# A change to a kernel

A Trainium2 kernel in raw Bass. Each change is traced through the code before it is run; then its result is given, and at the end why.

## The inputs

From the reference program:

~~~python
kernel_name = 'mk_seq_preln_d2_jaxref_r8_cc8c81'
~~~

The reference program's inputs, by name, type and shape:

~~~text
L0_attn_x: float32 [8, 512, 128]
L0_attn_qkv_w: float32 [128, 384]
L0_attn_qkv_b: float32 [384]
L0_attn_qn_scale: float32 [8]
L0_attn_qn_bias: float32 [8]
L0_attn_kn_scale: float32 [8]
L0_attn_kn_bias: float32 [8]
L0_attn_ttt_gate: float32 [128, 512]
L0_attn_ttt_val: float32 [128, 512]
L0_attn_ttt_proj: float32 [512, 128]
L0_attn_proj_w: float32 [128, 128]
L0_attn_proj_b: float32 [128]
L0_ffn_centroids: float32 [8, 128]
L0_ffn_ln_g: float32 [8, 128]
L0_ffn_ln_b: float32 [8, 128]
L0_ffn_w1: float32 [8, 512, 128]
L0_ffn_b1: float32 [8, 512]
L0_ffn_w2: float32 [8, 128, 512]
L0_ffn_b2: float32 [8, 128]
L1_attn_Wq: float32 [8, 8]
L1_attn_Wk: float32 [8, 8]
L1_attn_Wv: float32 [8, 8]
L1_ffn_integration_weight: float32 [128]
L1_ffn_mu: float32 [128]
L1_ffn_router_w1: float32 [128, 32]
L1_ffn_router_b1: float32 [32]
L1_ffn_router_w2: float32 [32, 8]
L1_ffn_router_b2: float32 [8]
L1_ffn_halt_w1: float32 [128, 32]
L1_ffn_halt_b1: float32 [32]
L1_ffn_halt_w2: float32 [32, 1]
L1_ffn_halt_b2: float32 [1]
L1_ffn_expert_w1: float32 [8, 256, 64]
L1_ffn_expert_b1: float32 [8, 64]
L1_ffn_expert_w2: float32 [8, 64, 384]
L1_ffn_expert_b2: float32 [8, 384]
L1_ffn_shared_w1: float32 [256, 64]
L1_ffn_shared_b1: float32 [64]
L1_ffn_shared_w2: float32 [64, 384]
L1_ffn_shared_b2: float32 [384]
L1_ffn_shared_weight: float32 []
L1_ffn_refine_w1: float32 [128, 256]
L1_ffn_refine_b1: float32 [256]
L1_ffn_refine_w2: float32 [256, 128]
L1_ffn_refine_b2: float32 [128]
~~~

## The kernel

This version passes the check below. Parts that the changes do not touch are left out, as marked.

~~~python
from contextlib import ExitStack
import concourse.bass as bass
import numpy as np
from concourse import mybir
FP32 = mybir.dt.float32
BF16 = mybir.dt.bfloat16
F32R = mybir.dt.float32r
I32 = mybir.dt.int32
U32 = mybir.dt.uint32
ALU = mybir.AluOpType
ACT = mybir.ActivationFunctionType
AXX = mybir.AxisListType.X
P = 128
SEQS, SEQ = 8, 512
TOKENS = SEQS * SEQ
TILES = TOKENS // P
# ... lines 17 to 42 left out
def constant_columns():
    row = np.arange(P)[:, None]
    col = np.arange(P)[None, :]
    sel = np.zeros((P, 2 * PAIRS, P))
# ... lines 47 to 71 left out
    for name, a in parts.items():
        a = np.asarray(a, np.float32)
        cols[name] = (at, at + a.shape[1])
        at += a.shape[1]
# ... lines 76 to 78 left out
    def __init__(self, eng, sem, base=0):
        self.eng, self.sem, self.base, self.n = eng, sem, base, 0
# ... lines 81 to 103 left out
class Core:
# ... lines 105 to 107 left out
    def sb(self, ctx, name, shape, dt=FP32):
        return ctx.enter_context(self.nc.sbuf_tensor(name, shape, dt))
    def sem(self, name):
        self.sems.append(self.nc.alloc_semaphore(name=name))
        return self.sems[-1]
# ... lines 113 to 120 left out
def spread(ap, n=P):
    return row(ap).to_broadcast([n, ap.shape[0]])
# ... lines 123 to 125 left out
def load_phase(k):
# ... lines 127 to 129 left out
    with nc.Block() as block:
# ... lines 131 to 137 left out
        def _(dve):
            dve.memset(k.act_scratch[:, :], 1.0)
            dve.memset(k.zeros[:, :], 0.0).then_inc(ready, 1)
# ... lines 141 to 148 left out
def statistics_phase(k, name, mean, rstd, st, src=None):
# ... lines 150 to 152 left out
    n = mean.shape[1]
# ... lines 154 to 409 left out
def gradient_phase(k, name):
    nc = k.nc
    m = {n: k.sem(f"{name}_{n}") for n in (
# ... lines 413 to 415 left out
        "dgate_added", "table_ready")}
    G_BANK, V_BANK, HT_BANK, R_BANK, DH_BANK, PROJ_BANK, VAL_BANK, GATE_BANK = k.bank
    LAST = TILES - 1
    with ExitStack() as ctx:
        def sb(n, shape, dt=FP32):
            return k.sb(ctx, f"{name}_{n}", shape, dt)
        def two(n, shape, dt=FP32):
            return [sb(f"{n}{a}", shape, dt) for a in range(2)]
# ... lines 424 to 443 left out
        with nc.Block() as block:
# ... lines 445 to 463 left out
            def _(pe):
# ... lines 465 to 512 left out
                for b in (PROJ_BANK, VAL_BANK, GATE_BANK):
                    nc.tensor.matmul(b[:, :], k.zeros[:, 0:P], k.zeros[:, :], start=True, stop=False)
# ... lines 515 to 523 left out
            def _(act):
# ... lines 525 to 545 left out
                nc.scalar.activation(k.act_scratch[:, 1:2], k.act_scratch[:, 0:1], ACT.Sqrt).then_inc(m["table_ready"], 1)
                act.wait_ge(m["table_ready"], 1)
# ... lines 548 to 610 left out
def muon_phase(k, name, next_table):
# ... lines 612 to 618 left out
    m = {n: k.sem(f"{name}_{n}") for n in (
# ... lines 620 to 622 left out
        "step_done", "updated", "I_ready", "table_ready")}
    with ExitStack() as ctx:
# ... lines 625 to 639 left out
        with nc.Block() as block:
# ... lines 641 to 718 left out
            def _(act):
# ... lines 720 to 745 left out
                nc.scalar.activation(k.act_scratch[:, 1:2], k.act_scratch[:, 0:1], next_table).then_inc(m["table_ready"], 1)
                act.wait_ge(m["table_ready"], 1)
# ... lines 748 to 813 left out
def query_phase(k, clear):
# ... lines 815 to 820 left out
    with ExitStack() as ctx:
# ... lines 822 to 831 left out
        with nc.Block() as block:
            @block.sync
            def _(sp):
                sp.dma_start(pw[:, :], d["L0_attn_proj_w"]).then_inc(loaded, 16)
                sp.dma_start(pb[:, :], spread(d["L0_attn_proj_b"])).then_inc(loaded, 16)
                for to in clear:
                    n = to.shape[1] // 2 if to.shape[1] > P else P
                    cells = to.rearrange("(p a) (b c) -> p (a b) c", p=P, c=n)
                    sp.dma_start(cells, k.zeros[:, 0:2 * n].bitcast(FP32).unsqueeze(1).to_broadcast([P, cells.shape[1], n])
# ... lines 841 to 1015 left out
                nc.tensor.matmul(k.bank[4][:, 0:TILES * E], k.c("before"), flat, start=True, stop=True)
# ... lines 1017 to 1060 left out
def sort_phase(k, f):
    nc, d = k.nc, k.dram
    w_loaded, bias_loaded, lnb_ready = k.sem("experts_loaded"), k.sem("b_loaded"), k.sem("lnb_spread")
    scattered, sorted_loaded = k.sem("xl_scattered"), k.sem("sorted_loaded")
# ... lines 1065 to 1068 left out
    with ExitStack() as ctx:
# ... lines 1070 to 1072 left out
        with nc.Block() as block:
            @block.sync
            def _(sp):
# ... lines 1076 to 1082 left out
                sp.wait_ge(scattered, 16 * TILES)
# ... lines 1084 to 1088 left out
            def _(pool):
                for t in range(TILES):
                    pool.indirect_dma_start(out=f.sorted_in, out_offset=bass.IndirectOffsetOnAxis(ap=f.pos[:, t:t + 1], axis=0),
                                            in_=f.xl[:, t, :], in_offset=None).then_inc(scattered, 16)
# ... lines 1093 to 1134 left out
def experts_phase(k, f):
# ... lines 1136 to 1143 left out
    with ExitStack() as ctx:
# ... lines 1145 to 1169 left out
        with nc.Block() as block:
# ... lines 1171 to 1179 left out
            def _(pool):
# ... lines 1181 to 1185 left out
                for t in range(TILES):
                    pool.indirect_dma_start(out=fetched[:, t, :], out_offset=None, in_=f.sorted_out,
                                            in_offset=bass.IndirectOffsetOnAxis(ap=f.pos[:, t:t + 1], axis=0)
# ... lines 1189 to 1421 left out
def route_phase(k, g):
# ... lines 1423 to 1425 left out
    hid_done, hid_ready, log_done, log_copied = k.sem("r_hid_done"), k.sem("r_hid_ready"), k.sem("log_done"), k.sem("log_copied")
# ... lines 1427 to 1437 left out
    with ExitStack() as ctx:
        be = k.sb(ctx, "expert_bias", [E, BIAS])
# ... lines 1440 to 1479 left out
        with nc.Block() as block:
# ... lines 1481 to 1537 left out
            def _(pool):
                @pairs(pool)
                def _(i, a):
# ... lines 1541 to 1544 left out
                    nc.gpsimd.tensor_tensor(tiles_of(g.stage, t)[:, :, 0:P], xc[:, :, :], per_token(k.rstd, t), ALU.mult
# ... lines 1546 to 1563 left out
                xs = g.stage[:, :, P + META:ROW]
                c.link(nc.gpsimd.tensor_tensor(xs, xs, g.rb2[:, :].unsqueeze(1).to_broadcast([P, TILES, P]), ALU.add))
            @block.tensor
            def _(pe):
                pe.wait_ge(loaded, 80)
                def logits(t):
                    pe.wait_ge(hid_ready, t + 1)
# ... lines 1571 to 1575 left out
                for t in range(CHUNKS):
# ... lines 1577 to 1579 left out
                    for j in range(CT):
                        last = nc.tensor.transpose(k.bank[0][:, j * P:(j + 1) * P], g.stage[:, t * CT + j, 0:P], k.ident)
# ... lines 1582 to 1585 left out
                    nc.tensor.matmul(k.bank[1][0:RH, :], w1[:, :], xT[a][:, :], start=True, stop=True
                                     ).then_inc(hid_done, 1)
# ... lines 1588 to 1590 left out
                nc.tensor.matmul(k.bank[4][:, 0:TILES * E], k.c("before"), flat, start=True, stop=True)
# ... lines 1592 to 1594 left out
            def _(act):
# ... lines 1596 to 1598 left out
                def _(i, a):
                    t = i * 2 + a
                    act.wait_ge(xT_done, t + 1)
                    wait(act, hid_done, t - 1)
                    nc.scalar.copy(xT[a][:, :], k.bank[0][:, :]).then_inc(xT_copied, 1)
                    act.wait_ge(hid_done, t + 1)
                    wait(act, log_done, t)
                    nc.scalar.activation(hid[:, :], k.bank[1][0:RH, :], ACT.Gelu, bias=b1[:, 0:1]).then_inc(hid_ready, 1)
# ... lines 1607 to 1610 left out
            def _(dve):
# ... lines 1612 to 1616 left out
                nc.vector.memset(g.stage[:, :, P:P + META], 0.0).then_inc(order, 1)
# ... lines 1618 to 1622 left out
                def _(i):
                    dve.wait_ge(xf_ready, i + 1)
                    xs = tiles_of(g.stage, i)
# ... lines 1626 to 1652 left out
                c.mark(nc.vector.tensor_tensor(ex[:, 0, :], rk[:, 0, :], rk[:, 1, :], ALU.max))
                c.mark(nc.vector.tensor_tensor(ex[:, 1, :], rk[:, 0, :], rk[:, 1, :], ALU.min))
                c.link(nc.vector.tensor_tensor(one[:, :], best[:, 0, :], best[:, 1, :], ALU.add))
                c.mark(nc.vector.tensor_scalar(ex[:, :, :], ex[:, :, :], -1.0, float(E), ALU.mult, ALU.add))
                c.link(nc.vector.reciprocal(one[:, :], one[:, :]))
                c.link(nc.vector.tensor_scalar(bit2[:, :, :], ex[:, :, :], 4.0, None, ALU.is_ge))
                c.link(nc.vector.scalar_tensor_tensor(out=ex[:, :, :], in0=bit2[:, :, :], scalar=-4.0, in1=ex[:, :, :],
                                                      op0=ALU.mult, op1=ALU.add))
                c.link(nc.vector.tensor_scalar(bit1[:, :, :], ex[:, :, :], 2.0, None, ALU.is_ge))
                c.mark(nc.vector.scalar_tensor_tensor(out=pair[:, :, :], in0=bit2[:, :, :], scalar=2.0, in1=bit1[:, :, :],
                                                      op0=ALU.mult, op1=ALU.add))
                c.link(nc.vector.scalar_tensor_tensor(out=low[:, :, :], in0=bit1[:, :, :], scalar=-2.0, in1=ex[:, :, :],
                                                      op0=ALU.mult, op1=ALU.add))
                c.mark(nc.vector.tensor_tensor(same[:, :], pair[:, 0, :], pair[:, 1, :], ALU.is_equal))
                c.mark(nc.vector.tensor_scalar(alt[:, :], pair[:, 0, :], -0.5, 2.5, ALU.mult, ALU.add))
                c.link(nc.vector.tensor_tensor(bit1[:, :, :], bit1[:, :, :], low[:, :, :], ALU.subtract))
                c.mark(mul(nc, alt[:, :], alt[:, :], pair[:, 0, :]))
                c.link(mul(nc, bit1[:, :, :], bit1[:, :, :], same[:, :].unsqueeze(1).to_broadcast([P, 2, TILES])))
                c.mark(nc.vector.scalar_tensor_tensor(out=cls[:, :], in0=pair[:, 1, :], scalar=-1.0, in1=alt[:, :],
                                                      op0=ALU.add, op1=ALU.add))
                c.link(nc.vector.tensor_tensor(low[:, :, :], low[:, :, :], bit1[:, :, :], ALU.add))
                c.link(nc.vector.scalar_tensor_tensor(out=alt[:, :], in0=bit2[:, 0, :], scalar=6.0, in1=cls[:, :],
                                                      op0=ALU.add, op1=ALU.subtract))
                c.link(mul(nc, alt[:, :], alt[:, :], same[:, :]))
                c.link(nc.vector.tensor_tensor(cls[:, :], cls[:, :], alt[:, :], ALU.add))
                c.link(nc.vector.tensor_scalar(cls[:, :], cls[:, :], -1.0, float(E), ALU.mult, ALU.add))
                nc.vector.tensor_tensor(oh[:, :, :], over_e(cls[:, :]), rank8, ALU.is_equal).then_inc(oh_ready, 1)
                c.mark(nc.vector.tensor_scalar(inv[:, :, :], low[:, :, :], -1.0, 1.0, ALU.mult, ALU.add))
                dve.wait_ge(sw_ready, 1)
                c.link(nc.vector.tensor_scalar(sw[:, 1:2], sw[:, 0:1], -1.0, 1.0, ALU.mult, ALU.add))
                c.link(nc.vector.tensor_scalar(one[:, :], one[:, :], sw[:, 1:2], None, ALU.mult))
                c.mark(nc.vector.tensor_scalar(g.weight[:, 2, :], k.c("ones")[:, 0:SORTED], sw[:, 0:1], None, ALU.mult))
                for s in range(2):
                    c.mark(mul(nc, wgt[:, s, :], sel[:, 0, :], best[:, s, :]))
                for s in range(2):
                    c.mark(mul(nc, bit2[:, s, :], sel[:, 1, :], best[:, 1 - s, :]))
                    at = P + 6 * s
                    c.mark(nc.vector.tensor_copy(g.stage[:, :, at:at + 3], inv[:, s, :].unsqueeze(2).to_broadcast([P, TILES, 3])))
                    c.mark(nc.vector.tensor_copy(g.stage[:, :, at + 3:at + 6], low[:, s, :].unsqueeze(2).to_broadcast([P, TILES, 3])))
                c.link(nc.vector.tensor_copy(g.stage[:, :, P + KINDS + 2], k.c("token")))
                c.link(nc.vector.tensor_tensor(wgt[:, :, :], wgt[:, :, :], bit2[:, :, :], ALU.add))
                for s in range(2):
                    c.mark(mul(nc, g.stage[:, :, P + KINDS + s], wgt[:, s, :], one[:, :]))
                dve.wait_ge(count_done, 1)
                tot_ps = k.bank[5][:, 0:TILES * E].rearrange("p (t e) -> p e t", e=E)
                pre_ps = k.bank[4][:, 0:TILES * E].rearrange("p (t e) -> p t e", e=E)
                c.link(nc.vector.tensor_copy(total[:, :, :], tot_ps))
                def flat(t):
                    return t[:, :, :].rearrange("p e t -> p (e t)")
                c.link(nc.vector.tensor_tensor_scan(flat(incl), k.c("starts"), flat(total), 0.0, ALU.mult, ALU.add))
                c.mark(nc.vector.tensor_tensor(total[:, :, :], incl[:, :, :], total[:, :, :], ALU.subtract))
                c.link(nc.vector.tensor_tensor(cmp[:, :, :], incl[:, :, TILES - 1:TILES].to_broadcast([P, E, TILES]),
                                               k.c("tilestart").unsqueeze(1).to_broadcast([P, E, TILES]), ALU.is_gt))
                c.link(nc.vector.tensor_reduce(ntile[:, :], cmp[:, :, :], AXX, ALU.add))
                c.link(nc.vector.tensor_tensor_scan(ends[:, :], k.c("ones")[:, 0:E], ntile[:, :], 0.0, ALU.mult, ALU.add))
                c.link(nc.vector.tensor_tensor(firsts[:, :], ends[:, :], ntile[:, :], ALU.subtract))
                c.link(nc.vector.tensor_scalar(firsts[:, :], firsts[:, :], float(P), None, ALU.mult))
                c.link(nc.vector.tensor_tensor(total[:, :, :], total[:, :, :],
                                               firsts[:, :].unsqueeze(2).to_broadcast([P, E, TILES]), ALU.add))
                c.link(nc.vector.tensor_tensor(key[:, :, :], pre_ps, total[:, :, :].rearrange("p e t -> p t e"), ALU.add))
                c.link(mul(nc, key[:, :, :], key[:, :, :], oh[:, :, :]))
                c.link(nc.vector.tensor_reduce(pos[:, :], key[:, :, :], AXX, ALU.add))
                c.link(nc.vector.tensor_copy(g.pos[:, :], pos[:, :]))
                slots = k.c("slot").unsqueeze(2).to_broadcast([P, SORTED, E - 1])
                c.link(nc.vector.tensor_tensor(scmp[:, :, 0:E - 1], slots,
                                               ends[:, 0:E - 1].unsqueeze(1).to_broadcast([P, SORTED, E - 1]), ALU.is_ge))
                c.link(nc.vector.tensor_reduce(scls[:, :], scmp[:, :, 0:E - 1], AXX, ALU.add))
                c.link(nc.vector.tensor_scalar(scls[:, :], scls[:, :], -1.0, float(E), ALU.mult, ALU.add))
                c.link(nc.vector.tensor_tensor(scmp[:, :, :], scls[:, :].unsqueeze(2).to_broadcast([P, SORTED, E]),
                                               k.c("rank8").unsqueeze(1).to_broadcast([P, SORTED, E]), ALU.is_equal))
                for s in range(2):
                    c.link(mul(nc, sgrp[:, :, :], scmp[:, :, :],
                               k.c(f"group{s}").unsqueeze(1).to_broadcast([P, SORTED, E])))
                    c.link(nc.vector.tensor_reduce(sg[:, :, s], sgrp[:, :, :], AXX, ALU.add))
                c.link(nc.vector.tensor_copy(g.group[:, :, :], sg[:, :, :]))
                dve.wait_ge(xr_ready, CHUNKS)
def dynamics_phase(k, g, out):
    nc = k.nc
    ROUNDS = SORTED // (2 * CT)
    STEPS = [(it, u) for it in range(2) for u in range(2)]
# ... lines 1733 to 1738 stand in the diff
        "exp_ready", "ln_ready", "xm_ready", "vel_ready", "state_ready", "meta_ready", "order")}
    sorted_loaded = [k.sem(f"sorted_loaded{c}") for c in range(2 * ROUNDS)]
    xr_loaded = [k.sem(f"xr_loaded{u}") for u in range(2)]
    w1_loaded = [k.sem(f"w1_loaded{u}") for u in range(2)]
    stored = [k.sem(f"out_stored{u}") for u in range(2)]
    rows = out.rearrange("s t c -> (s t) c")
    z_use, h_use = {}, {}
    def use(table, *key):
        table[key] = len(table)
    def refined_in(i, n):
        return (i - 1, n) if n < 2 and i > 0 else None
    def behind(i, n):
        return (i, n - 1) if n else (i - 1, 3)
    def prepared_in(i, n):
        return (i + 1) * 2 + n - 2 if n >= 2 and i < LAST else None
    for c in range(2):
        use(z_use, "kind", c)
        use(z_use, "x", c)
    for i in range(ROUNDS):
        for n, (it, u) in enumerate(STEPS):
            use(h_use, i, n, 0)
            use(h_use, i, n, 1)
            if refined_in(i, n):
                use(h_use, "refine", i - 1, n, 0)
                use(h_use, "refine", i - 1, n, 1)
            use(h_use, i, n, 2)
            if refined_in(i, n):
                use(z_use, "refined", i - 1, n)
            if prepared_in(i, n) is not None:
                use(z_use, "kind", prepared_in(i, n))
                use(z_use, "x", prepared_in(i, n))
            if n in (1, 2):
                use(z_use, "vel", i, n - 1)
            if (i, n) != (0, 0):
                use(z_use, "state", *behind(i, n))
    for u in range(2):
        if u == 1:
            use(z_use, "state", LAST, 3)
        for j in range(2):
            use(h_use, "refine", LAST, u, j)
        use(z_use, "refined", LAST, u)
    def bank_of(h):
        return HB[h % 3]
    with ExitStack() as ctx:
        def two(n, shape, dt=FP32):
            return [k.sb(ctx, f"{n}{u}", shape, dt) for u in range(2)]
        kind = [two(f"kindT{r}", [META, SEQ], BF16) for r in range(2)]
        x0T, xr = g.spare[0:2], g.spare[2:4]
        xT, vT = two("stateT", [P, SEQ]), two("velT", [P, SEQ])
        state, vel = two("state", [P, SEQ]), two("vel", [P, SEQ])
        hp = two("expert_hidden", [P, 2, SEQ])
        hr = two("refine_hidden", [P, 2, SEQ])
        tt = two("tanh_a_g", [P, 2, 3, SEQ])
        bb = two("ctrl_b", [P, 3, SEQ])
        xm = two("x_minus_mu", [P, SEQ])
        th = two("halt", [P, CT])
        xx = two("result", [P, SEQ])
        L = k.sb(ctx, "softplus", [P, 3, SEQ])
        s1 = k.sb(ctx, "sum_v", [P, SEQ])
        s2 = k.sb(ctx, "sum_g", [P, SEQ])
        w1 = two("tile_w1", [P, CT, 2, 2 * P])
        idf = k.sb(ctx, "row_number_f", [P, SORTED])
        ids = k.sb(ctx, "row_number", [P, SORTED], I32)
        def tiles(t):
            return t.rearrange("p (t c) -> p t c", c=P)
        def chunk(c):
            return slice(c * CT, (c + 1) * CT)
        def state_in(i, u, it):
            return g.sorted[:, chunk(i * 2 + u), 0:P] if it == 0 else tiles(state[u][:, :])
        def first_column(it):
            return P if it == 0 else 0
        with nc.Block() as block:
            @block.sync
            def _(sp):
                def sorted_rows(c, cols):
                    return g.rows[c * SEQ:(c + 1) * SEQ, cols].rearrange("(t p) c -> p t c", p=P)
                def weights(c):
                    group = nc.values_load_multi_w_load_instructions(
                        g.group[0:1, c * CT:(c + 1) * CT, :].rearrange("p t s -> p (t s)"), [mybir.EngineType.SP],
                        min_val=0, max_val=E - 1,
                        skip_runtime_bounds_check_because="it picks one of eight constants between 0 and 7")[1]
                    for t in range(CT):
                        for s in range(2):
                            sp.dma_start(w1[c % 2][:, t, s, :], g.w1rows[:, bass.ds(group[t * 2 + s] * (2 * P), 2 * P)]
                                         ).then_inc(w1_loaded[c % 2], 16)
                def rows_to_add_to(i, u):
                    sp.dma_start(tiles(xr[u][:, :]), sorted_rows(i * 2 + u, slice(P + META, ROW))).then_inc(xr_loaded[u], 16)
                for u in range(2):
                    weights(u)
                sp.wait_ge(m["scattered"], 16 * TILES)
                for c in range(2 * ROUNDS):
                    sp.dma_start(g.sorted[:, chunk(c), :], sorted_rows(c, slice(0, P + META))).then_inc(sorted_loaded[c], 16)
                for u in range(2):
                    rows_to_add_to(0, u)
                for i in range(1, ROUNDS):
                    for u in range(2):
                        sp.wait_ge(m["hid_done"], h_use[i - 1, 2 + u, 1] + 1)
                        weights(i * 2 + u)
                    for u in range(2):
                        sp.wait_ge(m["z_read"], z_use["refined", i - 1, u] + 1)
                        rows_to_add_to(i, u)
                for u in range(2):
                    sp.wait_ge(stored[u], 16 * CT * ROUNDS)
            @block.gpsimd
            def _(pool):
                def spread_row(t):
                    return t[:, :].unsqueeze(1).to_broadcast([P, CT, P])
                def output(i, u):
                    c = i * 2 + u
                    pool.wait_ge(m["z_read"], z_use["refined", i, u] + 1)
                    pool.wait_ge(m["meta_ready"], 2 * (c + 1))
                    for t in range(CT):
                        pool.indirect_dma_start(out=rows, out_offset=bass.IndirectOffsetOnAxis(
                            ap=ids[:, c * CT + t:c * CT + t + 1], axis=0), in_=xx[u][:, t * P:(t + 1) * P], in_offset=None,
                            bounds_check=TOKENS - 1, oob_is_err=False).then_inc(stored[u], 16)
                for t in range(TILES):
                    pool.indirect_dma_start(out=g.rows, out_offset=bass.IndirectOffsetOnAxis(ap=g.pos[:, t:t + 1], axis=0),
                                            in_=g.stage[:, t, :], in_offset=None).then_inc(m["scattered"], 16)
                for i in range(ROUNDS):
                    for n, (it, u) in enumerate(STEPS):
                        o = i * 4 + n
                        if it == 0:
                            pool.wait_ge(sorted_loaded[i * 2 + u], 16)
                        wait(pool, m["state_ready"], o - 1)
                        nc.gpsimd.tensor_tensor(tiles(xm[u][:, :]), state_in(i, u, it), spread_row(g.mu), ALU.subtract
                                                ).then_inc(m["xm_ready"], 1)
                        if refined_in(i, n):
                            output(i - 1, n)
                output(LAST, 0)
                output(LAST, 1)
            @block.tensor
            def _(pe):
                def transposed(z, src, rows=P):
                    wait(pe, m["z_read"], z)
                    for j in range(CT):
                        last = nc.tensor.transpose(Z[0:rows, j * P:(j + 1) * P], src(j), k.ident)
                    last.then_inc(m["z_done"], 1)
                def kind_of(c):
                    pe.wait_ge(sorted_loaded[c], 16)
                    transposed(z_use["kind", c], lambda j: g.sorted[:, c * CT + j, P:P + META], META)
                def x_of(c):
                    transposed(z_use["x", c], lambda j: g.sorted[:, c * CT + j, 0:P])
                def block_of(t):
                    return lambda j: t[:, j * P:(j + 1) * P]
                def state_of(i, n):
                    pe.wait_ge(m["state_ready"], i * 4 + n + 1)
                    transposed(z_use["state", i, n], block_of(state[n % 2]))
                def groups_of(c):
                    return nc.values_load_multi_w_load_instructions(
                        g.group[0:1, c * CT:(c + 1) * CT, :].rearrange("p t s -> p (t s)"), [mybir.EngineType.PE],
                        min_val=0, max_val=E - 1,
                        skip_runtime_bounds_check_because="it picks one of eight constants between 0 and 7")[1]
                def refine_hidden(i, u, j):
                    h = h_use["refine", i, u, j]
                    wait(pe, m["hid_ready"], h - 2)
                    nc.tensor.matmul(bank_of(h)[:, :], g.rw1[:, j * P:(j + 1) * P], xT[u][:, :], start=True, stop=True
                                     ).then_inc(m["hid_done"], 1)
                def refined(i, u):
                    pe.wait_ge(m["hid_ready"], h_use["refine", i, u, 1] + 1)
                    wait(pe, m["z_read"], z_use["refined", i, u])
                    for t in range(CT):
                        for j in range(2):
                            last = nc.tensor.matmul(Z[:, t * P:(t + 1) * P], hr[u][:, j, t * P:(t + 1) * P],
                                                    g.rw2[:, j, :], start=j == 0, stop=j == 1)
                    last.then_inc(m["z_done"], 1)
                def step(i, n):
                    (it, u), o = STEPS[n], i * 4 + n
                    c, c0 = i * 2 + u, first_column(it)
                    kT = kind[i % 2][u]
                    group = groups_of(c)
                    if it == 0:
                        pe.wait_ge(m["z_read"], z_use["x", c] + 1)
                        moving = [x0T[u]]
                        pe.wait_ge(w1_loaded[u], 16 * 2 * CT * (i + 1))
                    else:
                        pe.wait_ge(m["z_read"], z_use["state", i, u] + 1)
                        moving = [xT[u], vT[u]]
                    def expert_hidden(s):
                        h = h_use[i, n, s]
                        hb = bank_of(h)
                        wait(pe, m["hid_ready"], h - 2)
                        for t in range(CT):
                            cols = slice(t * P, (t + 1) * P)
                            nc.tensor.matmul(hb[:, cols], g.b1flat[s][:, bass.ds(group[t * 2 + s] * P, P)], kT[0:KINDS, cols],
                                             start=True, stop=False)
                            for kt, x in enumerate(moving):
                                last = nc.tensor.matmul(hb[:, cols], w1[u][:, t, s, kt * P:(kt + 1) * P], x[:, cols],
                                                        start=False, stop=kt == len(moving) - 1)
                        last.then_inc(m["hid_done"], 1)
                    expert_hidden(0)
                    expert_hidden(1)
                    if refined_in(i, n):
                        pe.wait_ge(m["z_read"], z_use["state", i - 1, 2 + n] + 1)
                        refine_hidden(i - 1, n, 0)
                        refine_hidden(i - 1, n, 1)
                    h = h_use[i, n, 2]
                    wait(pe, m["hid_ready"], h - 2)
                    for kt, x in enumerate(moving):
                        last = nc.tensor.matmul(bank_of(h)[:, :], g.w1s[:, kt, :], x[:, :], start=kt == 0,
                                                stop=kt == len(moving) - 1)
                    last.then_inc(m["hid_done"], 1)
                    for t in range(CT):
                        cols = slice(t * P, (t + 1) * P)
                        for s in range(3):
                            x = t * 3 + s
                            cb = CB[x % 4]
                            wait(pe, m["ctrl_read"], o * SETS + x - 3)
                            if t == 0:
                                pe.wait_ge(m["hid_ready"], h_use[i, n, s] + 1)
                            if (t, s) == (CT - 1, 2) and o:
                                state_of(*behind(i, n))
                            if s == 2:
                                last = nc.tensor.matmul(cb[:, c0:CTRL + 1], g.hs[u][:, cols], g.w2s[:, c0:], start=True, stop=True)
                            else:
                                at = bass.ds(group[t * 2 + s] * CTRL + c0, CTRL - c0)
                                nc.tensor.matmul(cb[:, c0:CTRL], kT[0:KINDS, cols], g.b2flat[s][:, at], start=True, stop=False)
                                last = nc.tensor.matmul(cb[:, c0:CTRL], hp[u][:, s, cols], g.w2flat[:, at], start=False, stop=True)
                            last.then_inc(m["ctrl_done"], 1)
                        if t == 0 and refined_in(i, n):
                            refined(i - 1, n)
                        if t == 0 and prepared_in(i, n) is not None:
                            kind_of(prepared_in(i, n))
                        if t == 1 and prepared_in(i, n) is not None:
                            x_of(prepared_in(i, n))
# ... lines 1963 to 1971 stand in the diff
                for u in range(2):
                    if u == 1:
                        state_of(LAST, 3)
                    pe.wait_ge(m["z_read"], z_use["state", LAST, 2 + u] + 1)
                    for j in range(2):
                        refine_hidden(LAST, u, j)
                    refined(LAST, u)
            @block.scalar
            def _(act):
                def read_z(z, to, rows=P):
                    act.wait_ge(m["z_done"], z + 1)
                    nc.scalar.copy(to, Z[0:rows, :]).then_inc(m["z_read"], 1)
                def kind_of(c):
                    read_z(z_use["kind", c], kind[c // 2 % 2][c % 2][:, :], META)
                def x_of(c):
                    read_z(z_use["x", c], x0T[c % 2][:, :])
                def refine_gelu(i, u, j):
                    h = h_use["refine", i, u, j]
                    act.wait_ge(m["hid_done"], h + 1)
                    nc.scalar.activation(hr[u][:, j, :], bank_of(h)[:, :], ACT.Gelu, bias=g.rb1[:, j:j + 1]
                                         ).then_inc(m["hid_ready"], 1)
                def softplus(o):
                    for part, cols in enumerate((slice(0, EARLY), slice(EARLY, SEQ))):
                        act.wait_ge(m["min_ready"], o * 2 + part + 1)
                        nc.scalar.activation(L[:, :, cols], L[:, :, cols], ACT.Exp).then_inc(m["exp_ready"], 1)
                    act.wait_ge(m["exp_ready"], o * 2 + 2)
                    nc.scalar.activation(L[:, :, :], L[:, :, :], ACT.Ln, bias=1.0).then_inc(m["ln_ready"], 1)
                def step(i, n):
                    (it, u), o = STEPS[n], i * 4 + n
                    def gelu(s, to, rows, bias):
                        h = h_use[i, n, s]
                        act.wait_ge(m["hid_done"], h + 1)
                        nc.scalar.activation(to, bank_of(h)[0:rows, :], ACT.Gelu, bias=bias).then_inc(m["hid_ready"], 1)
                    gelu(0, hp[u][:, 0, :], P, 0.0)
                    gelu(1, hp[u][:, 1, :], P, 0.0)
                    if refined_in(i, n):
                        refine_gelu(i - 1, n, 0)
                        refine_gelu(i - 1, n, 1)
                    gelu(2, g.hs[u][0:ONE, :], ONE, g.b1s[:, 0:1])
                    wait(act, m["table_ready"], o)
                    nc.scalar.activation(k.act_scratch[:, 1:2], k.act_scratch[:, 0:1], ACT.Exp).then_inc(m["table_ready"], 1)
                    for t in range(CT):
                        cols = slice(t * P, (t + 1) * P)
                        for s in range(3):
                            x = t * 3 + s
                            cb = CB[x % 4]
                            act.wait_ge(m["ctrl_done"], o * SETS + x + 1)
                            if x == 0:
                                wait(act, m["state_ready"], o - 1)
                            if s == 2:
                                nc.scalar.activation(th[u][:, t:t + 1], cb[:, CTRL:CTRL + 1], ACT.Tanh, scale=0.5)
                            if it == 0:
                                nc.scalar.activation(tt[u][:, 1, s, cols], cb[:, 2 * P:CTRL], ACT.Tanh, scale=0.5)
                            else:
                                nc.scalar.activation(tt[u][:, :, s, cols], cb[:, 0:CTRL].rearrange("p (n c) -> p n c", c=P)[:, 0:3:2, :],
                                                     ACT.Tanh, scale=0.5)
                            nc.scalar.copy(bb[u][:, s, cols], cb[:, P:2 * P]).then_inc(m["ctrl_read"], 1)
                            if (t, s) == (1, 0) and prepared_in(i, n) is not None:
                                kind_of(prepared_in(i, n))
                            if (t, s) == (2, 0) and prepared_in(i, n) is not None:
                                x_of(prepared_in(i, n))
                    softplus(o)
                for c in range(2):
                    kind_of(c)
                    x_of(c)
                for i in range(ROUNDS):
                    for n in range(4):
                        step(i, n)
                for u in range(2):
                    for j in range(2):
                        refine_gelu(LAST, u, j)
            @block.vector
            def _(dve):
                c = Chain(dve, m["order"])
                def meta(n):
                    at = chunk(n)
                    dve.wait_ge(sorted_loaded[n], 16)
                    c.mark(nc.vector.tensor_copy(g.weight[:, 0:2, at], g.sorted[:, at, P + KINDS:P + KINDS + 2].rearrange("p t s -> p s t")))
                    c.link(nc.vector.tensor_scalar(idf[:, at], g.sorted[:, at, P + KINDS + 2], float(OFFSET), None, ALU.add))
                    nc.vector.tensor_copy(ids[:, at], idf[:, at]).then_inc(m["meta_ready"], 2)
                def clamp(o, u, cols, sets):
                    dve.wait_ge(m["ctrl_read"], o * SETS + sets)
                    wait(dve, m["state_ready"], o)
                    nc.vector.tensor_scalar(L[:, :, cols], bb[u][:, :, cols], CLAMP, None, ALU.min).then_inc(m["min_ready"], 1)
                def read_z(z, to):
                    dve.wait_ge(m["z_done"], z + 1)
                    nc.vector.tensor_copy(to, Z[:, :]).then_inc(m["z_read"], 1)
                def state_of(i, n):
                    read_z(z_use["state", i, n], xT[n % 2][:, :])
                def refined(i, u):
                    wait(dve, stored[u], i * 16 * CT)
                    dve.wait_ge(xr_loaded[u], 16 * (i + 1))
                    dve.wait_ge(m["z_done"], z_use["refined", i, u] + 1)
                    nc.vector.tensor_tensor(xx[u][:, :], xr[u][:, :], Z[:, :], ALU.add).then_inc(m["z_read"], 1)
# ... lines 2066 to 2130 left out
def emit(nc, dram, cols, out):
    with ExitStack() as ctx:
        k = Core(nc, ctx, dram)
        k.x = k.sb(ctx, "x_res", [P, TILES, P])
        k.const = k.sb(ctx, "const_sb", list(dram["const"].shape))
        k.zeros = k.sb(ctx, "zeros", [P, 512], BF16)
# ... lines 2137 to 2194 left out
        with ExitStack() as dyn:
            room = k.sb(dyn, "token_rows", [P, TILES * ROW])
            g.stage = room[:, :].rearrange("p (t c) -> p t c", c=ROW)
# ... lines 2198 to 2220 left out
def kernel(**inputs):
# ... lines 2222 to 2227 left out
    dram = {n: nc.dram_tensor(n, a.shape if a.ndim else (1,), mybir.dt.from_np(a.dtype), kind="ExternalInput").ap()
            for n, a in arrays.items()}
    arrays = {n: a.reshape(a.shape or (1,)) for n, a in arrays.items()}
# ... lines 2231 to 2234 left out
~~~

## The check

Each version is built for the chip and then run in the instruction-level simulator with its race detector on. The run must end, and the outputs must be finite and agree with the reference within bounds. A version can fail by a data race, a semaphore race, a deadlock, NaN or inf, wrong values, a read of memory that it has not written, or a refusal by the build. The simulator fills memory that was never written with NaN and refuses most reads of bytes that still belong to an earlier tile.

## Change 1, to the kernel above

~~~diff
--- before.py
+++ after.py
@@ -1733,6 +1733,8 @@
     SETS = 3 * CT
     LAST = ROUNDS - 1
     EARLY = (CT - 1) * P
+    nothing = k.zeros[:, :].bitcast(FP32)
+    ZCOLS = nothing.shape[1]
     Z, HB, CB = k.bank[0], k.bank[1:4], k.bank[4:8]
     m = {n: k.sem(n) for n in (
         "scattered", "z_done", "z_read", "hid_done", "hid_ready", "ctrl_done", "ctrl_read", "min_ready", "table_ready",
@@ -1963,9 +1965,18 @@
                         if t == 2 and n in (1, 2):
                             pe.wait_ge(m["vel_ready"], i * 2 + n)
                             transposed(z_use["vel", i, n - 1], block_of(vel[n - 1]))
+                def zeros(n):
+                    for _ in range(n):
+                        nc.tensor.matmul(HB[0][:, 0:ZCOLS], nothing[:, 0:P], nothing[:, :], start=True, stop=True)
+                for t in range(TILES // 4, TILES):
+                    pe.wait_ge(m["scattered"], 16 * (t + 1))
+                    zeros(3)
+                zeros(12)
                 for c in range(2):
                     kind_of(c)
+                    zeros(2)
                     x_of(c)
+                    zeros(2)
                 for i in range(ROUNDS):
                     for n in range(4):
                         step(i, n)
~~~

### Trace

1. Hunk 1 adds two names in `dynamics_phase`: `nothing = k.zeros[:, :].bitcast(FP32)` and `ZCOLS = nothing.shape[1]`. Hunk 2, in the tensor block just before the first `kind_of`/`x_of` loop, adds `zeros(n)`, which issues matmuls into `HB[0][:, 0:ZCOLS]` (bank 1). It adds a loop over t = TILES//4 .. TILES-1 that waits on `m["scattered"]`, then `zeros(12)`, and `zeros(2)` after each `kind_of` and each `x_of`.

2. Shapes. `k.zeros` is [P, 512] BF16, 1024 bytes a partition, so the bitcast gives [128, 256] FP32 and ZCOLS = 256. `nothing[:, 0:P]` is a [128, 128] stationary operand and `nothing[:, :]` a [128, 256] moving one. The output is 256 fp32 columns, 1024 bytes, inside one 2 KiB bank. Both inputs are SBUF and the output is PSUM, which suits the tensor engine. `query_phase` already takes `.bitcast(FP32)` of this buffer. The operands are legal.

3. Who writes the zeros? `dve.memset(k.zeros[:, :], 0.0).then_inc(ready, 1)` in `load_phase`, a separate Block long before. The buffer belongs to the `ctx` of `emit`, so its space is not handed to `room`. Zero bf16 bits are also zero fp32 bits, so the product is finite. No printed line rewrites the buffer.

4. Does bank 1 lose anything? Its users in this phase are `bank_of(h)` with h % 3 == 0, the first being h = 0 in `step(0, 0)`, after all the zeros in PE order. That group opens with `start=True` for each column range, so leftover zeros and written-bits do not matter. The scalar engine reads bank 1 only after `act.wait_ge(m["hid_done"], h + 1)`, and `zeros` increments nothing, so `hid_done` counts are unmoved. The previous reader of bank 1, the Gelu of `route_phase`, sits in an earlier Block. No bank conflict comes from this phase's printed lines.

5. Between `kind_of(c)` and `x_of(c)`, the transposes go to Z (bank 0) while the zeros go to bank 1. The `z_read` waits and `z_done` increments keep their order. Nothing there changes a count.

6. Can the new waits stall for ever? The pool block issues its 32 scatters first, with no wait before them: TILES = 4096/128 = 32. The total is 16 * 32 = 512. The PE waits run t = 8: 144, t = 9: 160, t = 20: 336, t = 31: 512. All are reachable, and nothing in the pool's scatter loop depends on PE. No deadlock.

7. Which increments can meet each wait? The pool loop is `pool.indirect_dma_start(out=g.rows, ...).then_inc(m["scattered"], 16)` for t = 0..31, with no wait between trips, so many DMAs may be in flight on one semaphore. The wait for 144 does not name DMAs 0..8: any mixture of engine completions summing to 144 meets it, DMA 9's early ones included. The Trainium skill's DMA page says each engine posts its own +1, that completion is not FIFO per issuing engine, and that two DMAs in flight sharing a semaphore can let a wait pass before the earlier one has landed.

8. Does the queue close it? All 32 go through the pool queue, but the same page orders neither completions between engines nor two DMAs on one queue, so it does not. The waits from 144 up to 496 (t = 8..30) are all partial. Only the last, 512, needs every increment.

9. Did an earlier wait have this form? The existing consumer is `sp.wait_ge(m["scattered"], 16 * TILES)`, the full total. The chunk loads, which are also issued without waits, use `sorted_loaded[c]`, one semaphore per chunk. `stored[u]` at `i * 16 * CT` is reached before round i's stores are issued, since the pool waits for `z_read` of that refine. So the printed waits of this phase avoid partial counts; the new ones do not.

10. Is harmlessness a defence? No bytes hang on the partial waits: the zeros read only `k.zeros`, and `kind_of` has its own `pe.wait_ge(sorted_loaded[c], 16)`. Values would therefore be right. The check, though, faults a wait that different increments can meet, whatever is read after it.

11. Weighing: operands, banks, counts and progress hold. The one fault is the run of partial waits on `scattered`, first met at t = 8 with value 144 and present on every schedule, because nothing orders the increments. The forecast is a semaphore race; the remaining doubt is whether the detector treats the pool queue's DMAs as ordered.

Verdict before the run: it fails with a semaphore race (chance of passing: 20 in 100).

### Result

The version failed with a semaphore race.

~~~text
SemaphoreRace: PE (I-7571) waits for semaphore $125 scattered >= 144, which can be met by Pool (I-7286) (incremented it to 16), Pool (I-7289) (incremented it to 32), Pool (I-7292) (incremented it to 48), Pool (I-7295) (incremented it to 64), Pool (I-7298) (incremented it to 80), Pool (I-7301) (incremented it to 96), Pool (I-7304) (incremented it to 112), Pool (I-7307) (incremented it to 128), Pool (I-7310) (incremented it to 144) and also by Pool (I-7331) (incremented it to 256), Pool (I-7334) (incremented it to 272), Pool (I-7337) (incremented it to 288), Pool (I-7340) (incremented it to 304), Pool (I-7343) (incremented it to 320), Pool (I-7346) (incremented it to 336), Pool (I-7349) (incremented it to 352), Pool (I-7352) (incremented it to 368), Pool (I-7355) (incremented it to 384): on hardware the wait may pass after either.
~~~

## Trying a fix

Step 7 already found this fault: PE (I-7571) is the t = 8 wait for 144. Increments to 16 up to 144 and later ones to 256 up to 384, all on $125 `scattered`, can meet it. The repair needs one semaphore per waited batch, with only full counts.

~~~diff
--- before.py
+++ after.py
@@ -1738,6 +1738,7 @@
     Z, HB, CB = k.bank[0], k.bank[1:4], k.bank[4:8]
     m = {n: k.sem(n) for n in (
-        "scattered", "z_done", "z_read", "hid_done", "hid_ready", "ctrl_done", "ctrl_read", "min_ready", "table_ready",
+        "z_done", "z_read", "hid_done", "hid_ready", "ctrl_done", "ctrl_read", "min_ready", "table_ready",
         "exp_ready", "ln_ready", "xm_ready", "vel_ready", "state_ready", "meta_ready", "order")}
+    scattered = [k.sem(f"scattered{b}") for b in range(TILES // CT)]
     sorted_loaded = [k.sem(f"sorted_loaded{c}") for c in range(2 * ROUNDS)]
     xr_loaded = [k.sem(f"xr_loaded{u}") for u in range(2)]
@@ -1828,5 +1829,6 @@
                 for u in range(2):
                     weights(u)
-                sp.wait_ge(m["scattered"], 16 * TILES)
+                for b in range(TILES // CT):
+                    sp.wait_ge(scattered[b], 16 * CT)
                 for c in range(2 * ROUNDS):
                     sp.dma_start(g.sorted[:, chunk(c), :], sorted_rows(c, slice(0, P + META))).then_inc(sorted_loaded[c], 16)
@@ -1856,5 +1858,5 @@
                 for t in range(TILES):
                     pool.indirect_dma_start(out=g.rows, out_offset=bass.IndirectOffsetOnAxis(ap=g.pos[:, t:t + 1], axis=0),
-                                            in_=g.stage[:, t, :], in_offset=None).then_inc(m["scattered"], 16)
+                                            in_=g.stage[:, t, :], in_offset=None).then_inc(scattered[t // CT], 16)
                 for i in range(ROUNDS):
                     for n, (it, u) in enumerate(STEPS):
@@ -1969,7 +1971,7 @@
                     for _ in range(n):
                         nc.tensor.matmul(HB[0][:, 0:ZCOLS], nothing[:, 0:P], nothing[:, :], start=True, stop=True)
-                for t in range(TILES // 4, TILES):
-                    pe.wait_ge(m["scattered"], 16 * (t + 1))
-                    zeros(3)
+                for b in range(TILES // 4 // CT, TILES // CT):
+                    pe.wait_ge(scattered[b], 16 * CT)
+                    zeros(3 * CT)
                 zeros(12)
                 for c in range(2):
~~~

With CT = 4, eight semaphores each receive four increments of 16, and every wait asks for the full 64. SP waits for all eight before it reads `g.rows`. PE paces on batches 2 to 7 and still issues 72 zero matmuls in that loop. Seven more semaphores are allocated, which likely fit. The remaining risks are a left-out use of the removed key and a hidden fault in the zero matmuls. Chance of passing: 86 in 100.

The patched version passed the check.

The pass confirms that full waits of 64 on separate semaphores close the race, and that no hidden fault stops the run; it was not run on a chip. The patch cures the fault. It gives up grain: six waits with twelve zero matmuls each replace 24 waits with three each, and the 72 matmuls stay. The forecast's doubt about a left-out use of the removed key did not come true. No other printed wait needs mending.

## Why change 1 failed

The deciding rule is in the Trainium skill's DMA page: DMAs sharing a semaphore need not complete in issue order, so a partial count names no particular transfer. Among the equal increments of these scatters, an uncounted one is harmless only when it is ordered after the wait or after the increments counted, and nothing orders them so. Before the change, the sole printed wait on this semaphore, `sp.wait_ge(m["scattered"], 16 * TILES)`, needed all 512.

On a chip, by the printed code, an early pass would only move the zero matmuls: they read `k.zeros`, and `kind_of` has its own `sorted_loaded` wait. Values would stand (not run).

The trace in hindsight. Steps 7 and 8 decided it, and they hold: several scatters are in flight on one semaphore, and the wait at t = 8 is the first partial one. Step 4's ordering of bank 1 after the Gelu of `route_phase` rests on unprinted lines of `emit`. The doubt in step 11, whether the detector orders the pool queue's DMAs, is settled: it does not for these scatters. Step 10's claim that values stay right was never run for the failing version. The patched version keeps the zero matmuls' operands and bank and passes, which bears out steps 2 to 5 on legality and bank use.

To carry over. When a change adds a wait on a semaphore that several unordered DMAs increment, check each increment that its value leaves uncounted: it must be ordered after the wait, or after the increments that the wait counts. Otherwise the wait is a semaphore race, even if nothing but timing depends on it.
